# A change to a kernel

A Trainium2 kernel in raw Bass. Each change is traced through the code before it is run; then its result is given, and at the end why.

## The inputs

From the reference program:

~~~python
kernel_name = 'mk_flamingo_gated_d2_seqx_r4_2cfd16'
~~~

The reference program's inputs, by name, type and shape:

~~~text
x: float32 [4, 512, 512]
ctx_1024: float32 [4, 512, 256]
g_xattn: float32 [2]
g_ffn: float32 [2]
L0_xattn_Wq: float32 [128, 256]
L0_xattn_bq: float32 [128]
L0_xattn_Wk: float32 [128, 256]
L0_xattn_bk: float32 [128]
L0_ffn_Wg: float32 [8, 512, 512]
L0_ffn_Wu: float32 [8, 512, 512]
L0_ffn_Wd: float32 [8, 512, 512]
L0_ffn_Ga: float32 [2, 512, 64]
L0_ffn_Gb: float32 [2, 64, 512]
L0_ffn_Ua: float32 [2, 512, 64]
L0_ffn_Ub: float32 [2, 64, 512]
L0_ffn_Da: float32 [2, 512, 64]
L0_ffn_Db: float32 [2, 64, 512]
L0_ffn_Wr: float32 [512, 8]
L0_ffn_temperature: float32 [1]
L1_xattn_Wq: float32 [512, 512]
L1_xattn_bq: float32 [512]
L1_xattn_Wk: float32 [256, 512]
L1_xattn_bk: float32 [512]
L1_xattn_Wv: float32 [256, 512]
L1_xattn_bv: float32 [512]
L1_xattn_Wkv_dca: float32 [256, 1024]
L1_xattn_bkv_dca: float32 [1024]
L1_xattn_qn_w: float32 [32]
L1_xattn_qn_b: float32 [32]
L1_xattn_kn_w: float32 [32]
L1_xattn_kn_b: float32 [32]
L1_xattn_kn_dca_w: float32 [32]
L1_xattn_kn_dca_b: float32 [32]
L1_xattn_Wo: float32 [512, 512]
L1_xattn_bo: float32 [512]
L1_ffn_rms_weight: float32 [512]
L1_ffn_router_w: float32 [512, 8]
L1_ffn_w_gate: float32 [8, 512, 256]
L1_ffn_w_up: float32 [8, 512, 256]
L1_ffn_w_down: float32 [8, 256, 512]
L1_ffn_sw_gate: float32 [512, 256]
L1_ffn_sw_up: float32 [512, 256]
L1_ffn_sw_down: float32 [256, 512]
~~~

## The kernel

This version passes the check below. Parts that the changes do not touch are left out, as marked.

~~~python
import concourse.bass as bass
from concourse import mybir
from contextlib import ExitStack
LOWER = 0.5 - 0.28768207245178085
CENTER = 0.36787944117144233
class Queue:
    def __init__(self, name):
        self.name, self.items, self.count = name, [], 0
    def op(self, fn, *waits, inc=True):
        self.items.append((fn, waits, (self.name, 1) if inc else None))
        self.count += inc
        return (self.name, self.count)
    def replay(self, eng, sems):
        seen = {}
        for fn, waits, inc in self.items:
            for name, value in waits:
                if value > seen.get(name, 0):
                    eng.wait_ge(sems[name], value)
                    seen[name] = value
            ins = fn(eng) if fn else None
            if inc:
                ins.then_inc(sems[inc[0]], inc[1])
class Turns:
    def __init__(self, places):
        self.places, self.at, self.free, self.held = places, 0, [()] * len(places), [False] * len(places)
    def take(self):
        i = next(j % len(self.places) for j in range(self.at, self.at + len(self.places))
                 if not self.held[j % len(self.places)])
        self.at = i + 1
        self.held[i] = True
        return i, self.places[i], self.free[i]
    def release(self, i, *tokens):
        self.free[i], self.held[i] = tokens, False
def flamingo(nc, a, out):
    f32, f32r = mybir.dt.float32, mybir.dt.float32r
    ALU, ACT, X_ = mybir.AluOpType, mybir.ActivationFunctionType, mybir.AxisListType.X
    P = 128
    SCALE = 32.0 ** -0.5
    pe, act, dve, pool, sp = (Queue(n) for n in ("pe", "act", "dve", "pool", "sp"))
    streams = {}
    def dma(dst, src, stream, *waits):
        sp.items.append((lambda e: e.dma_start(dst, src), waits, (stream, 16)))
        streams[stream] = streams.get(stream, 0) + 16
        return (stream, streams[stream])
    keep = ExitStack()
    def tensors(stack):
        return lambda name, shape, dt=f32: stack.enter_context(nc.sbuf_tensor(name, shape, dt))
    sb = tensors(keep)
    PS = keep.enter_context(nc.psum_tensor("PS", [P, 8, 512], f32))
    X = sb("X", [P, 16, 512])
    ident = sb("ident", [P, P])
    TG = sb("TG", [P, 4])
    graw = sb("graw", [P, 4])
    tinv = sb("tinv", [P, 2])
    RANK = sb("RANK", [P, 8])
    mhalf = sb("mhalf", [P, 64])
    WT = sb("WT", [P, 16, 8])
    st = sb("st", [P, 16, 6])
    mv = sb("mv", [P, 16, 2])
    vv = sb("vv", [P, 64])
    yy = sb("yy", [P, 64])
    tt_ = sb("tt_", [P, 64])
    rw, rs = [], []
    def barrier():
        for q in (pe, act, dve, pool, sp):
            q.items.append((None, tuple((o.name, o.count) for o in (pe, act, dve, pool) if o is not q), None))
    for i in range(16):
        xl = dma(X[:, i, :], a["x"][i * P:(i + 1) * P, :], "ld_x")
    dma(graw[:, :], a["g"], "ld_c")
    cl = dma(tinv[:, 0:1], a["temp"], "ld_c")
    t = pool.op(lambda e: e.memset(ident[:, :], 0.0))
    t_id = pool.op(lambda e: e.affine_select(out=ident[:, :], in_=ident[:, :], compare_op=ALU.not_equal, fill=1.0,
                                             base=0, pattern=[[-1, P]], channel_multiplier=1), t)
    t_mh = pool.op(lambda e: e.memset(mhalf[:, :], -0.5))
    for i in range(8):
        t_rank = dve.op(lambda e, i=i: e.memset(RANK[:, i:i + 1], 8.0 - i))
    t_tg = act.op(lambda e: e.activation(TG[:, :], graw[:, :], ACT.Tanh), cl)
    t_ti = dve.op(lambda e: e.reciprocal(tinv[:, 1:2], tinv[:, 0:1]), cl)
    dve.items.append((None, (t_tg,), None))
    factors = Turns(list(range(4)))
    def rsqrt(var, eps, n, *waits):
        i, _, free = factors.take()
        v, y, w = (x[:, 16 * i:16 * i + n] for x in (vv, yy, tt_))
        t = pool.op(lambda e: e.tensor_scalar(v, var, eps, None, ALU.add), *waits)
        t = pool.op(lambda e: e.tensor_tensor(y, v, mhalf[:, 0:n], ALU.pow), t, *free)
        t = pool.op(lambda e: e.tensor_tensor(w, y, y, ALU.mult), t)
        t = pool.op(lambda e: e.tensor_tensor(w, w, v, ALU.mult), t)
        t = pool.op(lambda e: e.tensor_scalar(w, w, -0.5, 1.5, ALU.mult, ALU.add), t)
        return i, y, pool.op(lambda e: e.tensor_tensor(y, y, w, ALU.mult), t)
    def row_stats(ts, *waits):
        for i in ts:
            s = dve.op(lambda e, i=i: e.bn_stats(st[:, i, :], X[:, i, :]), *waits)
        for i in ts:
            s = dve.op(lambda e, i=i: e.bn_aggr(mv[:, i, :], st[:, i, :]), s)
        return s
    def transpose4(src, banks, *waits):
        i, bank, free = banks.take()
        def fn(e):
            for c in range(4):
                last = e.transpose(PS[:, bank, c * P:(c + 1) * P], src(c), ident[:, :])
            return last
        return i, bank, pe.op(fn, *waits, *free)
    def mm3(e, out_, a_, b_, start, stop):
        e.matmul(out_, a_[0], b_[0], start=start, stop=False)
        e.matmul(out_, a_[0], b_[1], start=False, stop=False)
        return e.matmul(out_, a_[1], b_[0], start=False, stop=stop)
    def both(pair, *index):
        return tuple(x[index] for x in pair)
    def pair_of(sb, name, shape):
        return tuple(sb(name + h, shape, f32r) for h in "hl")
    ALL = slice(None)
    def split(dst, src, q, *waits):
        th = act.op(lambda e: e.activation(dst[0], src, ACT.Copy), *waits)
        return th, q.op(lambda e: e.tensor_tensor(dst[1], src, dst[0].bitcast(f32), ALU.subtract), th)
    def row_tools(sb, tag, NW, wide):
        WK_ = [sb(f"wrk{tag}{i}", [P, 512]) for i in range(NW)]
        gsum = [sb(f"gsum{tag}{i}", [P, 4, 16]) for i in range(4)]
        rows, stats = Turns(WK_), Turns(gsum)
        def head_norm(src, t, dst, *free):
            s3 = src[:, :].rearrange("p (h d) -> p h d", d=32)
            gi, gs, gfree = stats.take()
            def b32(v):
                return v.unsqueeze(2).to_broadcast([P, 16, 32])
            t = dve.op(lambda e: e.tensor_reduce(gs[:, 0, :], s3, axis=X_, op=ALU.add), t, *gfree)
            t = dve.op(lambda e: e.tensor_scalar(gs[:, 1, :], gs[:, 0, :], 1.0 / 32, None, ALU.mult), t)
            t = wide.op(lambda e: e.tensor_tensor(s3, s3, b32(gs[:, 1, :]), ALU.subtract), t)
            yield
            if wide is pool:
                yield
            i, sq, fr = rows.take()
            t = act.op(lambda e: e.activation(sq[:, :], src[:, :], ACT.Square), t, *fr)
            yield
            t = dve.op(lambda e: e.tensor_reduce(gs[:, 2, :], sq[:, :].rearrange("p (h d) -> p h d", d=32),
                                                 axis=X_, op=ALU.add), t)
            rows.release(i, t)
            t = dve.op(lambda e: e.tensor_scalar(gs[:, 3, :], gs[:, 2, :], 1.0 / 32, None, ALU.mult), t)
            iq, y, t = rsqrt(gs[:, 3, :], 1e-6, 16, t)
            yield
            t = wide.op(lambda e: e.tensor_tensor(dst.rearrange("p (h d) -> p h d", d=32), s3, b32(y), ALU.mult),
                       t, *free)
            stats.release(gi, t)
            factors.release(iq, t)
            return t
        return rows, head_norm
    def rounds(*gens):
        gens = list(gens)
        while gens:
            gens = [g for g in gens if next(g, "done") != "done"]
    Kd = nc.dram_tensor("Kd", (4, 4, 2, P, 512), f32, kind="Internal").ap()
    Vd = nc.dram_tensor("Vd", (4, 512, 512), f32, kind="Internal").ap()
    lnp = sb("lnp", [P, 8])
    t_lnp = dma(lnp[:, :], a["lnp"], "ld_c2")
    ph = ExitStack()
    sb = tensors(ph)
    wqT, wkT = pair_of(sb, "wqT", [P, 2, P]), pair_of(sb, "wkT", [P, 2, P])
    bqk = sb("bqk", [P, 2])
    CT = [sb("CTa", [P, 2, 512])] * 2
    qT = [pair_of(sb, "qTa", [P, 512])] * 2
    kT = [pair_of(sb, "kTa", [P, 512])] * 2
    CY = [pair_of(sb, f"CY{i}", [P, 2, 768]) for i in range(2)]
    AT = [sb(f"ATa{i}", [P, 4, 512]) for i in range(2)]
    wraw = AT[1]
    ATT = pair_of(sb, "ATTa", [P, 4, 512])
    XN = [sb(f"XNa{i}", [P, 512]) for i in range(2)]
    XT = pair_of(sb, "XTa", [P, 4, 512])
    mx = sb("mxa", [P, 2, 16])
    sm = sb("sma", [P, 2, 16])
    wl = dma(bqk[:, :], a["bqk0"], "ld_a")
    for j, (dst, name) in enumerate(((wqT, "wqT0"), (wkT, "wkT0"))):
        wl = dma(wraw[:, j, 0:256].rearrange("p (c f) -> p c f", c=2), a[name].rearrange("(c p) f -> p c f", p=P), "ld_a")
    for j, dst in enumerate((wqT, wkT)):
        w_split = split(both(dst, ALL, ALL, ALL), wraw[:, j, 0:256].rearrange("p (c f) -> p c f", c=2), dve, wl)
    banks = Turns([0, 1, 2, 3, 4, 5])
    used_ct, used_qk, used_at, xn_free = [()], [()], [()] * 2, [()] * 2
    att_free = [()]
    s = row_stats(range(16), xl)
    iq0, rstd0, r0 = rsqrt(mv[:, :, 1], 1e-5, 16, s, t_mh)
    def load_ct(b):
        s_ = b % 2
        for c in range(2):
            ld = dma(CT[s_][:, c, :], a["ctxT"][b, c * P:(c + 1) * P, :], "ld_ct", *used_ct[0])
        for lo, to, n in ((0, 0, 512), (384, 512, 112), (496, 752, 16)):
            th, tl = split(both(CY[s_], ALL, ALL, slice(to, to + n)), CT[s_][:, :, lo:lo + n], dve, ld,
                           *cy_used[s_], *cy_free[s_], *t_zero)
        used_ct[0] = (tl,)
        cy_ready[b] = (th, tl)
        return cy_ready[b]
    t_zero, cy_ready = [], {}
    cy_used, cy_free = [()] * 2, [(), ()]
    for c in CY:
        for x in c:
            t_zero.append(pool.op(lambda e, x=x: e.memset(x[:, :, 624:752].bitcast(f32), 0.0)))
    def l0_front(b, ld):
        s_ = b % 2
        for j, (w, dst) in enumerate(((wqT, qT[s_]), (wkT, kT[s_]))):
            i, bank, free = banks.take()
            def fn(e, w=w, bank=bank):
                for c in range(2):
                    last = mm3(e, PS[:, bank, :], both(w, ALL, c), both(CY[s_], ALL, c, slice(0, 512)), c == 0, c == 1)
                return last
            t = pe.op(fn, *w_split, *ld, *free)
            cy_used[s_] = (t,)
            th = act.op(lambda e, j=j, dst=dst, bank=bank: e.activation(
                dst[0][:, :], PS[:, bank, :], ACT.Identity, bias=bqk[:, j:j + 1]), t, wl, *used_qk[0])
            tl = dve.op(lambda e, j=j, dst=dst, bank=bank: e.scalar_tensor_tensor(
                dst[1][:, :], PS[:, bank, :], bqk[:, j:j + 1], dst[0][:, :].bitcast(f32), ALU.add, ALU.subtract), th)
            banks.release(i, th, tl)
        yield
        for n in range(4):
            i, bank, free = banks.take()
            t = pe.op(lambda e, n=n, bank=bank: mm3(
                e, PS[:, bank, :], both(qT[s_], ALL, slice(n * P, (n + 1) * P)), both(kT[s_], ALL), True, True),
                th, tl, *free)
            used_qk[0] = (t,)
            k = b * 4 + n
            m = dve.op(lambda e, k=k, bank=bank: e.tensor_reduce(
                mx[:, 0, k:k + 1], PS[:, bank, :], axis=X_, op=ALU.max), t)
            m = dve.op(lambda e, k=k: e.tensor_scalar(mx[:, 1, k:k + 1], mx[:, 0, k:k + 1], -1.0, None, ALU.mult), m)
            ex = act.op(lambda e, k=k, n=n, bank=bank: e.activation(
                AT[s_][:, n, :], PS[:, bank, :], ACT.Exp, bias=mx[:, 1, k:k + 1],
                accum_out=sm[:, 0, k:k + 1]), m, *used_at[s_])
            banks.release(i, ex)
            yield
            r = dve.op(lambda e, k=k: e.reciprocal(sm[:, 1, k:k + 1], sm[:, 0, k:k + 1]), ex)
            at = dve.op(lambda e, k=k, n=n: e.tensor_scalar(
                AT[s_][:, n, :], AT[s_][:, n, :], sm[:, 1, k:k + 1], None, ALU.mult), r)
        l0_tok[b] = at
        yield
    def l0_back(b):
        s_ = b % 2
        at = l0_tok[b]
        tats, txt = [], []
        for n in range(4):
            k = b * 4 + n
            xn = dve.op(lambda e, k=k, n=n: e.tensor_scalar(
                XN[n % 2][:, :], X[:, k, :], mv[:, k, 0:1], rstd0[:, k:k + 1], ALU.subtract, ALU.mult),
                r0, *xn_free[n % 2])
            i, bank, t = transpose4(lambda c, n=n: XN[n % 2][:, c * P:(c + 1) * P], banks, xn, t_id)
            xn_free[n % 2] = (t,)
            txt += split(both(XT, ALL, ALL, slice(n * P, (n + 1) * P)),
                         PS[:, bank, :].rearrange("p (c t) -> p c t", c=4), dve, t, *att_free[0])
            banks.release(i, *txt[-2:])
            yield
        for c in range(4):
            i, bank, t = transpose4(lambda n, c=c: AT[s_][:, n, c * P:(c + 1) * P], banks, at)
            used_at[s_] = (t,)
            tats += split(both(ATT, ALL, c), PS[:, bank, :], dve, t, *att_free[0])
            banks.release(i, *tats[-2:])
            yield
        for n in range(4):
            k = b * 4 + n
            i, bank, free = banks.take()
            def fn(e, n=n, bank=bank):
                for c in range(4):
                    last = mm3(e, PS[:, bank, :], both(XT, ALL, c, slice(n * P, (n + 1) * P)), both(ATT, ALL, c),
                               c == 0, c == 3)
                return last
            t = pe.op(fn, *txt, *tats, *free)
            x_ = dve.op(lambda e, k=k, bank=bank: e.scalar_tensor_tensor(
                X[:, k, :], PS[:, bank, :], TG[:, 0:1], X[:, k, :], ALU.mult, ALU.add), t, t_tg)
            banks.release(i, x_)
            yield
        att_free[0] = (t,)
    WK, WV, WKd, WVd = (pair_of(sb, f"{n}1", [P, 2, 512]) for n in ("WK", "WV", "WKd", "WVd"))
    bk, bk3, bv, bv3 = (sb(f"{n}1", [P, 512]) for n in ("bk", "bk3", "bv", "bv3"))
    KN = [sb("KN", [P, 4, 512])] * 2
    VO = [sb(f"VO{i}", [P, 512]) for i in range(2)]
    KH = [sb(f"KH{i}", [P, 512], f32r) for i in range(2)]
    KL = [sb(f"KL{i}", [P, 512], f32r) for i in range(2)]
    rows, head_norm = row_tools(sb, "a", 7, dve)
    w_free = list(w_split)
    for j, (dst, name) in enumerate(((WK, "WK1"), (WV, "WV1"), (WKd, "WKd1"), (WVd, "WVd1"))):
        raw = wraw[:, 2 * (j % 2):2 * (j % 2) + 2, :]
        t = dma(raw, a[name].rearrange("(c p) f -> p c f", p=P), f"ld_wr{j % 2}", *w_free[-4:])
        w_free += split(both(dst, ALL, ALL, ALL), raw, dve, t)
    for dst, name in ((bk, "bk1"), (bk3, "bk31"), (bv, "bv1"), (bv3, "bv31")):
        wl1 = dma(dst[:, :], a[name], "ld_w1")
    used_at[1] = tuple(w_free)
    Kb = Turns([6, 7])
    kn_free, vo_free, kh_free = [()], [(), ()], [(), ()]
    def keys_values(b):
        s_ = b % 2
        def key_tile(n):
            i, bank, free = Kb.take()
            t = project_tile(n, WK, WKd, bank, free)
            wi, wk, fr = rows.take()
            bias = bk3 if n == 3 else bk
            t = dve.op(lambda e: e.tensor_tensor(wk[:, :], PS[:, bank, :], bias[:, :], ALU.add), t, *fr)
            Kb.release(i, t)
            kn_t[n] = yield from head_norm(wk, t, KN[s_][:, n, :], *kn_free[0])
            rows.release(wi, kn_t[n])
        def value_tile(n):
            i, bank, free = Kb.take()
            t = project_tile(n, WV, WVd, bank, free)
            vo, bias = VO[n % 2], bv3 if n == 3 else bv
            t = dve.op(lambda e: e.tensor_tensor(vo[:, :], PS[:, bank, :], bias[:, :], ALU.add), t, *vo_free[n % 2])
            Kb.release(i, t)
            vo_free[n % 2] = (dma(Vd[b, n * P:(n + 1) * P, :], vo[:, :], f"st_v{n % 2}", t),)
            yield
        def project_tile(n, w, wd, bank, free):
            prods = [(w, n * P if n < 3 else 512, c) for c in range(2)]
            if n == 3:
                prods += [(wd, 640, c) for c in range(2)]
            def fn(e):
                for j, (w_, o, c) in enumerate(prods):
                    last = mm3(e, PS[:, bank, :], both(CY[s_], ALL, c, slice(o, o + P)), both(w_, ALL, c),
                               j == 0, j == len(prods) - 1)
                return last
            t = pe.op(fn, wl1, *w_free, *cy_ready[b], *free)
            cy_free[s_] = (t,)
            return t
        def key_group(g):
            i, bank, t = transpose4(lambda n: KN[s_][:, n, g * P:(g + 1) * P], Kb, *kn_t)
            kn_free[0] = (t,)
            wi, wk, fr = rows.take()
            for lo, hi, p in ((0, 496, 2), (496, 512, 4)):
                ty = dve.op(lambda e, lo=lo, hi=hi, p=p: e.tensor_scalar(
                    wk[:, lo:hi], PS[:, bank, lo:hi], lnp[:, p:p + 1], lnp[:, p + 1:p + 2],
                    ALU.mult, ALU.add), t, t_lnp, *fr)
            Kb.release(i, ty)
            kh, kl = KH[g % 2], KL[g % 2]
            th = act.op(lambda e: e.activation(kh[:, :], wk[:, :], ACT.Copy), ty, *kh_free[g % 2])
            yield
            tl = pool.op(lambda e: e.tensor_tensor(
                kl[:, :], wk[:, :], kh[:, :].bitcast(f32), ALU.subtract), th, *kh_free[g % 2])
            rows.release(wi, tl)
            dma(Kd[b, g, 0], kh[:, :].bitcast(f32), f"st_k{g % 2}", th)
            kh_free[g % 2] = (dma(Kd[b, g, 1], kl[:, :].bitcast(f32), f"st_k{g % 2}", tl),)
            yield
        kn_t = [None] * 4
        active = []
        for n in range(4):
            active += [key_tile(n), value_tile(n)]
            active = [x for x in active if next(x, "done") != "done"]
            yield
        while active:
            active = [x for x in active if next(x, "done") != "done"]
            yield
        for g in range(4):
            yield from key_group(g)
    l0_tok, kv_done = {}, []
    def l0_all():
        ld = load_ct(0)
        yield from l0_front(0, ld)
        for b in range(4):
            back = l0_back(b)
            if b < 3:
                while b - 1 not in kv_done and b >= 1:
                    yield
                front = l0_front(b + 1, load_ct(b + 1))
                while front or back:
                    if front and next(front, "done") == "done":
                        front = None
                    if back and next(back, "done") == "done":
                        back = None
                    yield
            else:
                yield from back
    def kv_all():
        yield
        for b in range(4):
            while b not in cy_ready:
                yield
            yield from keys_values(b)
            kv_done.append(b)
    rounds(l0_all(), kv_all())
    factors.release(iq0, ("dve", dve.count))
    kv_stored = [(n, streams[n]) for n in ("st_v0", "st_v1", "st_k0", "st_k1")]
    barrier()
    ph.close()
    def router_top2(sc, mask, k, m_, *waits):
        sh = [P, 16, 8]
        def bc(v):
            return v[:, :].unsqueeze(2).to_broadcast(sh)
        rk = RANK[:, :].unsqueeze(1).to_broadcast(sh)
        t = waits
        for r in range(2):
            t = dve.op(lambda e: e.tensor_reduce(m_[:, :], sc[:, :, :], axis=X_, op=ALU.max), *t)
            t = dve.op(lambda e: e.tensor_tensor(k[:, :, :], sc[:, :, :], bc(m_), ALU.is_equal), t)
            t = dve.op(lambda e: e.tensor_tensor(k[:, :, :], k[:, :, :], rk, ALU.mult), t, t_rank)
            t = dve.op(lambda e: e.tensor_reduce(m_[:, :], k[:, :, :], axis=X_, op=ALU.max), t)
            t = dve.op(lambda e: e.tensor_tensor(k[:, :, :], k[:, :, :], bc(m_), ALU.is_equal), t)
            if r == 0:
                t = dve.op(lambda e: e.tensor_copy(mask[:, :, :], k[:, :, :]), t)
                t = (dve.op(lambda e: e.scalar_tensor_tensor(
                    sc[:, :, :], k[:, :, :], -10.0, sc[:, :, :], ALU.mult, ALU.add), t),)
            else:
                t = dve.op(lambda e: e.tensor_tensor(mask[:, :, :], mask[:, :, :], k[:, :, :], ALU.add), t)
        return t
    def moe(L, F, experts, n_router, weigh, scaled, lora):
        ph = ExitStack()
        sb = tensors(ph)
        NF = F // P
# ... lines 394 to 396 left out
        HH = sb(f"HH{L}", [P, 4, 2048], f32r)
        HL = sb(f"HL{L}", [P, 4, 2048], f32r)
        W = {"g": [sb(f"Wg{L}{h}", [P, 4, F], f32r) for h in "hl"],
             "u": [sb(f"Wu{L}{h}", [P, 4, F], f32r) for h in "hl"],
             "d": [sb(f"Wd{L}{h}", [P, NF, 512], f32r) for h in "hl"]}
        STG = [sb(f"STG{L}{i}", [P, 4 * F]) for i in range(2)]
        SG = sb(f"SG{L}", [P, NF, 512])
        MT = [sb(f"MT{L}{i}", [P, 512]) for i in range(2)]
        MH = sb(f"MH{L}", [P, NF, 512], f32r)
        ML = sb(f"ML{L}", [P, NF, 512], f32r)
        RH = sb(f"RH{L}", [P, 4, 8], f32r)
        RL = sb(f"RL{L}", [P, 4, 8], f32r)
        RR = sb(f"RR{L}", [P, 4, 8])
        if scaled:
            rmsw = sb(f"rmsw{L}", [P, 4])
            rl = dma(rmsw[:, :], a["rmsw"], f"ld_r{L}")
        if lora:
            LA = sb(f"LA{L}", [64, 512])
            LB = sb(f"LB{L}", [64, 512])
        banks = Turns(list(range(8)))
        rl = dma(RR[:, :, :], a[f"router{L}"].rearrange("(c p) e -> p c e", p=P), f"ld_r{L}")
        rh = act.op(lambda e: e.activation(RH[:, :, :], RR[:, :, :], ACT.Copy), rl)
        rlo = dve.op(lambda e: e.tensor_tensor(RL[:, :, :], RR[:, :, :], RH[:, :, :].bitcast(f32), ALU.subtract), rh)
        slot_free = {"g": (), "u": (), "d": ()}
        ready = {}
        stage_free = [(), ()]
        lora_free = [()]
        nst = [0]
        def prep(e_, which):
# ... lines 426 to 430 left out
            src = experts[e_][which]
            cols = F if which in "gu" else 512
            t = dma(stg[:, :].rearrange("p (c f) -> p c f", f=cols), src.rearrange("(c p) f -> p c f", p=P),
                    f"ld_s{L}{s_}", *stage_free[s_])
            if lora and e_ < 2:
                dma(LA[:, :], a[f"lora_{which}a"][e_], f"ld_l{L}", *lora_free[0])
                tl = dma(LB[:, :], a[f"lora_{which}b"][e_], f"ld_l{L}", *lora_free[0])
                for c in range(4):
                    i, bank, free = banks.take()
                    tm = pe.op(lambda e, c=c, bank=bank: e.matmul(
                        PS[:, bank, :], LA[:, c * P:(c + 1) * P], LB[:, :], start=True, stop=True), tl, *free)
                    td = dve.op(lambda e, c=c, bank=bank, stg=stg: e.tensor_tensor(
                        stg[:, c * 512:(c + 1) * 512], PS[:, bank, :], stg[:, c * 512:(c + 1) * 512], ALU.add), tm, t)
# ... lines 444 to 454 left out
        iq, rstd, r = rsqrt(mv[:, :, 1], 1e-5, 16, s)
# ... lines 456 to 463 left out
        xn_free = [(), ()]
# ... lines 465 to 487 left out
        i, bank, free = banks.take()
        def fn(e):
            for k in range(16):
                for c in range(4):
                    for j, (h, w) in enumerate(((HH, RH), (HH, RL), (HL, RH))):
                        last = e.matmul(PS[:, bank, k * 8:k * 8 + 8], h[:, c, k * P:(k + 1) * P], w[:, c, :],
                                        start=c == 0 and j == 0, stop=c == 3 and j == 2)
            return last
# ... lines 496 to 502 left out
        def gate(e_, j):
            wh, wl_ = W["g"]
            for f in range(NF):
                i, bank, free = banks.take()
                def fn(e, f=f, bank=bank):
                    for c in range(4):
                        rh_, rl_ = (h[:, c, j * 512:(j + 1) * 512] for h in (HH, HL))
                        fs = slice(f * P, (f + 1) * P)
                        e.matmul(PS[:, bank, :], wh[:, c, fs], rh_, start=c == 0, stop=False)
                        e.matmul(PS[:, bank, :], wh[:, c, fs], rl_, start=False, stop=False)
                        last = e.matmul(PS[:, bank, :], wl_[:, c, fs], rh_, start=False, stop=c == 3)
                    return last
# ... lines 515 to 520 left out
        def up(e_, j):
            wh, wl_ = W["u"]
            for f in range(NF):
                i, bank, free = banks.take()
                def fn(e, f=f, bank=bank):
                    for c in range(4):
                        rh_, rl_ = (h[:, c, j * 512:(j + 1) * 512] for h in (HH, HL))
                        fs = slice(f * P, (f + 1) * P)
                        e.matmul(PS[:, bank, :], wh[:, c, fs], rh_, start=c == 0, stop=False)
                        e.matmul(PS[:, bank, :], wh[:, c, fs], rl_, start=False, stop=False)
                        last = e.matmul(PS[:, bank, :], wl_[:, c, fs], rh_, start=False, stop=c == 3)
                    return last
# ... lines 533 to 545 left out
        def down(e_, j, final):
            wh, wl_ = W["d"]
            for q in range(4):
                i, bank, free = banks.take()
                def fn(e, q=q, bank=bank):
                    for f in range(NF):
                        mh, ml = (m[:, f, q * P:(q + 1) * P] for m in (MH, ML))
                        e.matmul(PS[:, bank, :], mh, wh[:, f, :], start=f == 0, stop=False)
                        e.matmul(PS[:, bank, :], mh, wl_[:, f, :], start=False, stop=False)
                        last = e.matmul(PS[:, bank, :], ml, wh[:, f, :], start=False, stop=f == NF - 1)
                    return last
                waits = [w for f in range(NF) for w in m_t[f]]
                t = pe.op(fn, *ready[e_, "d"], *waits, *free)
                k = 4 * j + q
                w = WT[:, k, e_:e_ + 1] if e_ < n_router else TG[:, 3:4]
# ... lines 561 to 587 left out
    def bc8(v):
        return v[:, :].unsqueeze(2).to_broadcast([P, 16, 8])
    def weigh0(lg, t):
        z, s_, w, fb, k, mask = rw
# ... lines 592 to 623 left out
        z, s_, w, fb, k, mask = rw
# ... lines 625 to 642 left out
    sb = tensors(ph)
    NPB = 3
    Wq, Wo = pair_of(sb, "Wq1", [P, 4, 512]), pair_of(sb, "Wo1", [P, 4, 512])
    bq, bt = (sb(f"{n}1", [P, 512]) for n in ("bq", "bt"))
    XS = pair_of(sb, "XS1", [P, 4, 512])
    QN = [sb(f"QN1{i}", [P, 4, 512]) for i in range(2)]
    V = [sb(f"V1{i}", [P, 4, 512]) for i in range(2)]
    TH = [sb("TH", [P, 512], f32r)]
    TL = [sb("TL", [P, 512], f32r)]
    QS = [sb(f"QS{i}", [96, 4, 512], f32r) for i in range(2)]
    KS = [sb(f"KS{i}", [96, 4, 512], f32r) for i in range(2)]
    Pt = [sb(f"Pt{i}", [P, 2, 512]) for i in range(NPB)]
    PT = [sb(f"PT{i}", [P, 2, 512]) for i in range(2)]
    CX = pair_of(sb, "CX1", [P, 4, 512])
    mxs = sb("mxs", [P, 4, 2, 4])
    ssum = sb("ssum", [P, 4, 6])
    RS = [sb(f"RS1{i}", [P, 4, 2, 4]) for i in range(2)]
    rows, head_norm = row_tools(sb, "b", 7, pool)
    w2 = []
    for raw, dst, name in ((V[1], Wq, "Wq1"), (QN[1], Wo, "Wo1")):
        t = dma(raw[:, :, :], a[name].rearrange("(c p) f -> p c f", p=P), "ld_w2" + name)
        w2 += split(both(dst, ALL, ALL, ALL), raw[:, :, :], dve, t)
    for dst, name in ((bq, "bq1"), (bt, "bo1")):
# ... lines 666 to 677 left out
    def xrows(b):
# ... lines 679 to 686 left out
        wi, wk, fr = rows.take()
        for n in range(5):
# ... lines 689 to 694 left out
            if n:
                i, bank, t = transpose4(lambda c, wk=last[1]: wk[:, c * P:(c + 1) * P], Mb, last[2])
                rows.release(last[0], t)
                def drain(n=n - 1, i=i, bank=bank, t=t):
                    ts = split(both(XS, ALL, ALL, slice(n * P, (n + 1) * P)),
                               PS[:, bank, :].rearrange("p (c t) -> p c t", c=4), dve, t, *free_of["xt"])
                    xs_t.extend(ts)
                    Mb.release(i, *ts)
# ... lines 703 to 707 left out
    def queries(b):
        tok["v", b] = dma(V[b % 2][:, :, :], Vd[b].rearrange("(n p) f -> p n f", p=P), f"ld_v{b % 2}",
                          *kv_stored, *v_free[b % 2])
        for n in range(4):
# ... lines 712 to 718 left out
            free_of["xt"] = (t,)
            def drain(n=n, i=i, bank=bank, t=t):
                wi, wk, fr = rows.take()
                td = dve.op(lambda e: e.tensor_tensor(wk[:, :], PS[:, bank, :], bq[:, :], ALU.add), t, *fr)
                Mb.release(i, td)
                norms.append(norm_tile(b, n, wi, wk, td))
            drains.append(drain)
            yield "stop"
    def norm_tile(b, n, wi, wk, td):
        td = yield from head_norm(wk, td, QN[b % 2][:, n, :], *free_of[f"qn{b % 2}"])
        rows.release(wi, td)
        tok["qn", b] = td
        if n == 3:
            tok["full", b] = True
    def stacks(b, g):
        s_ = g % 2
# ... lines 735 to 737 left out
        i, bank, t = transpose4(lambda n: QN[b % 2][:, n, g * P:(g + 1) * P], Tb, tok["qn", b])
        if g == 3:
            free_of[f"qn{b % 2}"] = (t,)
        wi, wk, fr = rows.take()
        ty = act.op(lambda e: e.activation(
            wk[:, :], PS[:, bank, :], ACT.Identity, bias=lnp[:, 1:2], scale=lnp[:, 0:1]), t, t_lnp, *fr)
        Tb.release(i, ty)
        TH_, TL_ = TH[0], TL[0]
        yield
        th = act.op(lambda e: e.activation(TH_[:, :], wk[:, :], ACT.Copy), ty, *free_of["th"])
        yield
        tl = pool.op(lambda e: e.tensor_tensor(
            TL_[:, :], wk[:, :], TH_[:, :].bitcast(f32), ALU.subtract), th, *free_of["th"])
# ... lines 751 to 760 left out
    def scores(n):
        b, g, q, pr = units[n]
        s_, m = g % 2, n % 4
        i, bk_, free = Sb.take()
        def fn(e):
            for j in range(2):
                last = e.matmul(PS[:, bk_[j], :], QS[s_][:, 2 * pr + j, q * P:(q + 1) * P],
                                KS[s_][:, 2 * pr + j, :], start=True, stop=True)
            return last
# ... lines 770 to 778 left out
    def exponentials(n):
        m, pb = n % 4, Pt[n % NPB]
        t1, i, b0, old = tok["max", n]
        for j in range(2):
            act.op(lambda e, j=j: e.activation(
                pb[:, j, 0:496], PS[:, b0 + j, 0:496], ACT.Exp, bias=mxs[:, m, 1, j:j + 1], scale=SCALE,
                accum_out=ssum[:, m, j:j + 1]), t1, *p_free[n % NPB], *old)
            te = act.op(lambda e, j=j: e.activation(
                pb[:, j, 496:512], PS[:, b0 + j, 496:512], ACT.Exp, bias=mxs[:, m, 1, 2 + j:3 + j], scale=SCALE,
                accum_out=ssum[:, m, 2 + j:3 + j]), t1)
        Sb.release(i, te)
        tok["exp", n] = te
# ... lines 791 to 830 left out
    def mix(n):
# ... lines 832 to 835 left out
        i, bank, free = tok["cx"]
        def fn(e):
            for c in range(4):
                for j in range(2):
                    h = 2 * pr + j
                    last = e.matmul(PS[32 * h:32 * h + 32, bank, q * P:(q + 1) * P],
                                    V[b % 2][:, c, (4 * g + h) * 32:(4 * g + h) * 32 + 32],
                                    pt[:, j, c * P:(c + 1) * P], start=c == 0, stop=c == 3,
                                    tile_position=(0, 32 * h))
            return last
        t = pe.op(fn, tok["pt", n, 0], tok["pt", n, 1], tok["v", b], *free)
        pt_free[n % 2] = (t,)
        if (q, pr) == (3, 1):
# ... lines 849 to 852 left out
            if g == 3:
                v_free[b % 2] = (t,)
    def mixed(b, g, wi, wk, t):
        while b and ("projected", b - 1) not in tok:
            yield
        ts = split(both(CX, ALL, g), wk[:, :], pool, t, *free_of["cx"])
        rows.release(wi, *ts)
        tok["cxt", b] = ts
    def project(b):
        for n in range(4):
# ... lines 863 to 871 left out
            if n == 3:
                free_of["cx"] = (t,)
            def drain(n=n, k=4 * b + n, i=i, bank=bank, t=t, tb=tb):
                if n == 3:
                    tok["projected", b] = True
                t_ = dve.op(lambda e: e.scalar_tensor_tensor(
                    X[:, k, :], PS[:, bank, :], TG[:, 1:2], X[:, k, :], ALU.mult, ALU.add), t, tb)
                Mb.release(i, t_)
            drains.append(drain)
            yield "stop"
    def drain_all():
        while drains:
            drains.pop(0)()
# ... lines 885 to 891 left out
    rounds(stacks(0, 0))
    def advance(gens, times=1):
        for _ in range(times):
            while gens:
                y = next(gens[0], "done")
                if y == "stop":
                    return
                if y != "done":
                    break
                gens.pop(0)
    def finish(gens):
        while gens:
            drain_all()
            advance(gens)
        drain_all()
# ... lines 907 to 952 left out
    sems = {n: keep.enter_context(nc.semaphore("s_" + n)) for n in ("pe", "act", "dve", "pool", *streams)}
# ... lines 954 to 956 left out
        def _(eng):
            sp.replay(eng, sems)
            eng.wait_ge(sems["st_out"], streams["st_out"])
        @block.tensor
        def _(eng):
            pe.replay(eng, sems)
        @block.scalar
        def _(eng):
            act.replay(eng, sems)
        @block.vector
        def _(eng):
            dve.replay(eng, sems)
        @block.gpsimd
        def _(eng):
            pool.replay(eng, sems)
def kernel(**inputs):
# ... lines 973 to 976 left out
    def rows(x, n=128):
        return np.broadcast_to(x.reshape(1, -1), (n, x.size))
    def per_head(x):
        return np.stack([x[..., 0:32], x[..., 32:64]])
# ... lines 981 to 1012 left out
    aps = {n[3:]: nc.dram_tensor(n, x.shape, mybir.dt.from_np(x.dtype), kind="ExternalInput").ap()
           for n, x in arrays.items()}
    out = nc.dram_tensor("out_0", (2048, 512), mybir.dt.float32, kind="ExternalOutput").ap()
# ... lines 1016 to 1019 left out
~~~

## The check

Each version is built for the chip and then run in the instruction-level simulator with its race detector on. The run must end, and the outputs must be finite and agree with the reference within bounds. A version can fail by a data race, a semaphore race, a deadlock, NaN or inf, wrong values, a read of memory that it has not written, or a refusal by the build. The simulator fills memory that was never written with NaN and refuses most reads of bytes that still belong to an earlier tile.

## Change 1, to the kernel above

~~~diff
--- before.py
+++ after.py
@@ -64,8 +64,6 @@
     def barrier():
         for q in (pe, act, dve, pool, sp):
             q.items.append((None, tuple((o.name, o.count) for o in (pe, act, dve, pool) if o is not q), None))
-    for i in range(16):
-        xl = dma(X[:, i, :], a["x"][i * P:(i + 1) * P, :], "ld_x")
     dma(graw[:, :], a["g"], "ld_c")
     cl = dma(tinv[:, 0:1], a["temp"], "ld_c")
     t = pool.op(lambda e: e.memset(ident[:, :], 0.0))
@@ -165,117 +163,164 @@
     XT = pair_of(sb, "XTa", [P, 4, 512])
     mx = sb("mxa", [P, 2, 16])
     sm = sb("sma", [P, 2, 16])
-    wl = dma(bqk[:, :], a["bqk0"], "ld_a")
-    for j, (dst, name) in enumerate(((wqT, "wqT0"), (wkT, "wkT0"))):
-        wl = dma(wraw[:, j, 0:256].rearrange("p (c f) -> p c f", c=2), a[name].rearrange("(c p) f -> p c f", p=P), "ld_a")
-    for j, dst in enumerate((wqT, wkT)):
-        w_split = split(both(dst, ALL, ALL, ALL), wraw[:, j, 0:256].rearrange("p (c f) -> p c f", c=2), dve, wl)
-    banks = Turns([0, 1, 2, 3, 4, 5])
-    used_ct, used_qk, used_at, xn_free = [()], [()], [()] * 2, [()] * 2
-    att_free = [()]
-    s = row_stats(range(16), xl)
-    iq0, rstd0, r0 = rsqrt(mv[:, :, 1], 1e-5, 16, s, t_mh)
+    WK, WV, WKd, WVd = (pair_of(sb, f"{n}1", [P, 2, 512]) for n in ("WK", "WV", "WKd", "WVd"))
+    bk, bk3, bv, bv3 = (sb(f"{n}1", [P, 512]) for n in ("bk", "bk3", "bv", "bv3"))
+    nmr = sb("nmr", [P, 16])
     def load_ct(b):
+        for c in range(2):
+            ct_loaded[b] = dma(CT[0][:, c, :], a["ctxT"][b, c * P:(c + 1) * P, :], "ld_ct", *used_ct[0])
+    def split_ct(b):
         s_ = b % 2
-        for c in range(2):
-            ld = dma(CT[s_][:, c, :], a["ctxT"][b, c * P:(c + 1) * P, :], "ld_ct", *used_ct[0])
         for lo, to, n in ((0, 0, 512), (384, 512, 112), (496, 752, 16)):
-            th, tl = split(both(CY[s_], ALL, ALL, slice(to, to + n)), CT[s_][:, :, lo:lo + n], dve, ld,
+            th, tl = split(both(CY[s_], ALL, ALL, slice(to, to + n)), CT[0][:, :, lo:lo + n], dve, ct_loaded[b],
                            *cy_used[s_], *cy_free[s_], *t_zero)
         used_ct[0] = (tl,)
         cy_ready[b] = (th, tl)
-        return cy_ready[b]
+        if b < 3:
+            load_ct(b + 1)
+    used_ct, used_qk, used_at, xn_free = [()], [()], [()] * 2, [()] * 2
+    att_free, ct_loaded = [()], {}
+    wl = dma(bqk[:, :], a["bqk0"], "ld_a")
+    for j, (dst, name) in enumerate(((wqT, "wqT0"), (wkT, "wkT0"))):
+        wl = dma(XN[j][:, 0:256].rearrange("p (c f) -> p c f", c=2), a[name].rearrange("(c p) f -> p c f", p=P), "ld_a")
+    load_ct(0)
+    raws = [AT[1][:, 0:2, :], AT[1][:, 2:4, :], AT[0][:, 0:2, :], AT[0][:, 2:4, :]]
+    big = ((WK, "WK1"), (WV, "WV1"), (WKd, "WKd1"), (WVd, "WVd1"))
+    raw_loaded = [dma(raw, a[name].rearrange("(c p) f -> p c f", p=P), f"ld_wr{j}")
+                  for j, (raw, (dst, name)) in enumerate(zip(raws, big))]
+    for dst, name in ((bk, "bk1"), (bk3, "bk31"), (bv, "bv1"), (bv3, "bv31")):
+        wl1 = dma(dst[:, :], a[name], "ld_w1")
+    xl = [dma(X[:, i, :], a["x"][i * P:(i + 1) * P, :], "ld_x") for i in range(16)]
+    for j, dst in enumerate((wqT, wkT)):
+        w_split = split(both(dst, ALL, ALL, ALL), XN[j][:, 0:256].rearrange("p (c f) -> p c f", c=2), dve, wl)
+    xn_free[:] = [tuple(w_split)] * 2
+    banks = Turns([0, 1, 2, 3, 4, 5])
     t_zero, cy_ready = [], {}
     cy_used, cy_free = [()] * 2, [(), ()]
     for c in CY:
         for x in c:
             t_zero.append(pool.op(lambda e, x=x: e.memset(x[:, :, 624:752].bitcast(f32), 0.0)))
-    def l0_front(b, ld):
-        s_ = b % 2
+    split_ct(0)
+    w_free = []
+    for raw, (dst, name), t in zip(raws, big, raw_loaded):
+        w_free += split(both(dst, ALL, ALL, ALL), raw, dve, t)
+    used_at[:] = [tuple(w_free)] * 2
+    first = {}
+    def stats():
+        for i in range(16):
+            t = row_stats([i], xl[i])
+            if i % 2:
+                yield
+        first["slot"], first["rstd"], r = rsqrt(mv[:, :, 1], 1e-5, 16, t, t_mh)
+        t = dve.op(lambda e: e.tensor_tensor(nmr[:, :], mv[:, :, 0], first["rstd"], ALU.mult), r)
+        first["ready"] = dve.op(lambda e: e.tensor_scalar(nmr[:, :], nmr[:, :], -1.0, None, ALU.mult), t)
+        yield
+    def l0_front(b):
+        s_, made = b % 2, []
         for j, (w, dst) in enumerate(((wqT, qT[s_]), (wkT, kT[s_]))):
             i, bank, free = banks.take()
             def fn(e, w=w, bank=bank):
                 for c in range(2):
                     last = mm3(e, PS[:, bank, :], both(w, ALL, c), both(CY[s_], ALL, c, slice(0, 512)), c == 0, c == 1)
                 return last
-            t = pe.op(fn, *w_split, *ld, *free)
-            cy_used[s_] = (t,)
+            made.append((i, bank, pe.op(fn, *w_split, *cy_ready[b], *free)))
+        cy_used[s_] = (made[1][2],)
+        yield
+        for j, dst in enumerate((qT[s_], kT[s_])):
+            i, bank, t = made[j]
             th = act.op(lambda e, j=j, dst=dst, bank=bank: e.activation(
                 dst[0][:, :], PS[:, bank, :], ACT.Identity, bias=bqk[:, j:j + 1]), t, wl, *used_qk[0])
             tl = dve.op(lambda e, j=j, dst=dst, bank=bank: e.scalar_tensor_tensor(
-                dst[1][:, :], PS[:, bank, :], bqk[:, j:j + 1], dst[0][:, :].bitcast(f32), ALU.add, ALU.subtract), th)
+                dst[1][:, :], PS[:, bank, :], bqk[:, j:j + 1], dst[0][:, :].bitcast(f32), ALU.add, ALU.subtract),
+                th, *used_qk[0])
             banks.release(i, th, tl)
         yield
-        for n in range(4):
-            i, bank, free = banks.take()
-            t = pe.op(lambda e, n=n, bank=bank: mm3(
-                e, PS[:, bank, :], both(qT[s_], ALL, slice(n * P, (n + 1) * P)), both(kT[s_], ALL), True, True),
-                th, tl, *free)
-            used_qk[0] = (t,)
-            k = b * 4 + n
-            m = dve.op(lambda e, k=k, bank=bank: e.tensor_reduce(
-                mx[:, 0, k:k + 1], PS[:, bank, :], axis=X_, op=ALU.max), t)
-            m = dve.op(lambda e, k=k: e.tensor_scalar(mx[:, 1, k:k + 1], mx[:, 0, k:k + 1], -1.0, None, ALU.mult), m)
-            ex = act.op(lambda e, k=k, n=n, bank=bank: e.activation(
-                AT[s_][:, n, :], PS[:, bank, :], ACT.Exp, bias=mx[:, 1, k:k + 1],
-                accum_out=sm[:, 0, k:k + 1]), m, *used_at[s_])
-            banks.release(i, ex)
-            yield
-            r = dve.op(lambda e, k=k: e.reciprocal(sm[:, 1, k:k + 1], sm[:, 0, k:k + 1]), ex)
-            at = dve.op(lambda e, k=k, n=n: e.tensor_scalar(
-                AT[s_][:, n, :], AT[s_][:, n, :], sm[:, 1, k:k + 1], None, ALU.mult), r)
+        got, done = {}, {}
+        for m in range(6):
+            if 2 <= m:
+                n = m - 2
+                k = b * 4 + n
+                r = dve.op(lambda e, k=k: e.reciprocal(sm[:, 1, k:k + 1], sm[:, 0, k:k + 1]), done[n])
+                at = act.op(lambda e, k=k, n=n: e.activation(
+                    AT[s_][:, n, :], AT[s_][:, n, :], ACT.Copy, scale=sm[:, 1, k:k + 1]), r)
+            if 1 <= m < 5:
+                n = m - 1
+                i, bank, t = got[n]
+                k = b * 4 + n
+                t = dve.op(lambda e, k=k, bank=bank: e.tensor_reduce(
+                    mx[:, 0, k:k + 1], PS[:, bank, :], axis=X_, op=ALU.max), t)
+                t = dve.op(lambda e, k=k: e.tensor_scalar(mx[:, 1, k:k + 1], mx[:, 0, k:k + 1], -1.0, None, ALU.mult), t)
+                done[n] = act.op(lambda e, k=k, n=n, bank=bank: e.activation(
+                    AT[s_][:, n, :], PS[:, bank, :], ACT.Exp, bias=mx[:, 1, k:k + 1],
+                    accum_out=sm[:, 0, k:k + 1]), t, *used_at[s_])
+                banks.release(i, done[n])
+            if m < 4:
+                i, bank, free = banks.take()
+                got[m] = i, bank, pe.op(lambda e, n=m, bank=bank: mm3(
+                    e, PS[:, bank, :], both(qT[s_], ALL, slice(n * P, (n + 1) * P)), both(kT[s_], ALL), True, True),
+                    th, tl, *free)
+                used_qk[0] = (got[m][2],)
+            yield
         l0_tok[b] = at
-        yield
     def l0_back(b):
         s_ = b % 2
-        at = l0_tok[b]
         tats, txt = [], []
+        def normal(n):
+            k = b * 4 + n
+            return act.op(lambda e, k=k, n=n: e.activation(
+                XN[n % 2][:, :], X[:, k, :], ACT.Identity, bias=nmr[:, k:k + 1], scale=first["rstd"][:, k:k + 1]),
+                first["ready"], *xn_free[n % 2])
+        def row(n, xn):
+            i, bank, t = transpose4(lambda c: XN[n % 2][:, c * P:(c + 1) * P], banks, xn, t_id)
+            xn_free[n % 2] = (t,)
+            def drain():
+                txt.extend(split(both(XT, ALL, ALL, slice(n * P, (n + 1) * P)),
+                                 PS[:, bank, :].rearrange("p (c t) -> p c t", c=4), dve, t, *att_free[0]))
+                banks.release(i, *txt[-2:])
+            return drain
+        def weights(c):
+            i, bank, t = transpose4(lambda n: AT[s_][:, n, c * P:(c + 1) * P], banks, l0_tok[b])
+            used_at[s_] = (t,)
+            def drain():
+                tats.extend(split(both(ATT, ALL, c), PS[:, bank, :], dve, t, *att_free[0]))
+                banks.release(i, *tats[-2:])
+            return drain
+        xn = normal(0)
+        yield
         for n in range(4):
-            k = b * 4 + n
-            xn = dve.op(lambda e, k=k, n=n: e.tensor_scalar(
-                XN[n % 2][:, :], X[:, k, :], mv[:, k, 0:1], rstd0[:, k:k + 1], ALU.subtract, ALU.mult),
-                r0, *xn_free[n % 2])
-            i, bank, t = transpose4(lambda c, n=n: XN[n % 2][:, c * P:(c + 1) * P], banks, xn, t_id)
-            xn_free[n % 2] = (t,)
-            txt += split(both(XT, ALL, ALL, slice(n * P, (n + 1) * P)),
-                         PS[:, bank, :].rearrange("p (c t) -> p c t", c=4), dve, t, *att_free[0])
-            banks.release(i, *txt[-2:])
+            drain = row(n, xn)
+            if n < 3:
+                xn = normal(n + 1)
+            yield
+            drain()
+        while b not in l0_tok:
             yield
         for c in range(4):
-            i, bank, t = transpose4(lambda n, c=c: AT[s_][:, n, c * P:(c + 1) * P], banks, at)
-            used_at[s_] = (t,)
-            tats += split(both(ATT, ALL, c), PS[:, bank, :], dve, t, *att_free[0])
-            banks.release(i, *tats[-2:])
-            yield
+            drain = weights(c)
+            yield
+            drain()
+        yield
         for n in range(4):
             k = b * 4 + n
             i, bank, free = banks.take()
-            def fn(e, n=n, bank=bank):
-                for c in range(4):
-                    last = mm3(e, PS[:, bank, :], both(XT, ALL, c, slice(n * P, (n + 1) * P)), both(ATT, ALL, c),
-                               c == 0, c == 3)
-                return last
-            t = pe.op(fn, *txt, *tats, *free)
+            for h in range(2):
+                def fn(e, h=h, n=n, bank=bank):
+                    for c in (2 * h, 2 * h + 1):
+                        last = mm3(e, PS[:, bank, :], both(XT, ALL, c, slice(n * P, (n + 1) * P)),
+                                   both(ATT, ALL, c), c == 0, c == 3)
+                    return last
+                t = pe.op(fn, *txt, *tats, *free)
+                if n == 3 and h:
+                    att_free[0] = (t,)
+                yield
             x_ = dve.op(lambda e, k=k, bank=bank: e.scalar_tensor_tensor(
                 X[:, k, :], PS[:, bank, :], TG[:, 0:1], X[:, k, :], ALU.mult, ALU.add), t, t_tg)
             banks.release(i, x_)
-            yield
-        att_free[0] = (t,)
-    WK, WV, WKd, WVd = (pair_of(sb, f"{n}1", [P, 2, 512]) for n in ("WK", "WV", "WKd", "WVd"))
-    bk, bk3, bv, bv3 = (sb(f"{n}1", [P, 512]) for n in ("bk", "bk3", "bv", "bv3"))
     KN = [sb("KN", [P, 4, 512])] * 2
     VO = [sb(f"VO{i}", [P, 512]) for i in range(2)]
     KH = [sb(f"KH{i}", [P, 512], f32r) for i in range(2)]
     KL = [sb(f"KL{i}", [P, 512], f32r) for i in range(2)]
     rows, head_norm = row_tools(sb, "a", 7, dve)
-    w_free = list(w_split)
-    for j, (dst, name) in enumerate(((WK, "WK1"), (WV, "WV1"), (WKd, "WKd1"), (WVd, "WVd1"))):
-        raw = wraw[:, 2 * (j % 2):2 * (j % 2) + 2, :]
-        t = dma(raw, a[name].rearrange("(c p) f -> p c f", p=P), f"ld_wr{j % 2}", *w_free[-4:])
-        w_free += split(both(dst, ALL, ALL, ALL), raw, dve, t)
-    for dst, name in ((bk, "bk1"), (bk3, "bk31"), (bv, "bv1"), (bv3, "bv31")):
-        wl1 = dma(dst[:, :], a[name], "ld_w1")
-    used_at[1] = tuple(w_free)
     Kb = Turns([6, 7])
     kn_free, vo_free, kh_free = [()], [(), ()], [(), ()]
     def keys_values(b):
@@ -285,7 +330,8 @@
             t = project_tile(n, WK, WKd, bank, free)
             wi, wk, fr = rows.take()
             bias = bk3 if n == 3 else bk
-            t = dve.op(lambda e: e.tensor_tensor(wk[:, :], PS[:, bank, :], bias[:, :], ALU.add), t, *fr)
+            yield
+            t = dve.op(lambda e: e.tensor_tensor(wk[:, :], PS[:, bank, :], bias[:, :], ALU.add), t, wl1, *fr)
             Kb.release(i, t)
             kn_t[n] = yield from head_norm(wk, t, KN[s_][:, n, :], *kn_free[0])
             rows.release(wi, kn_t[n])
@@ -293,7 +339,8 @@
             i, bank, free = Kb.take()
             t = project_tile(n, WV, WVd, bank, free)
             vo, bias = VO[n % 2], bv3 if n == 3 else bv
-            t = dve.op(lambda e: e.tensor_tensor(vo[:, :], PS[:, bank, :], bias[:, :], ALU.add), t, *vo_free[n % 2])
+            yield
+            t = dve.op(lambda e: e.tensor_tensor(vo[:, :], PS[:, bank, :], bias[:, :], ALU.add), t, wl1, *vo_free[n % 2])
             Kb.release(i, t)
             vo_free[n % 2] = (dma(Vd[b, n * P:(n + 1) * P, :], vo[:, :], f"st_v{n % 2}", t),)
             yield
@@ -306,17 +353,18 @@
                     last = mm3(e, PS[:, bank, :], both(CY[s_], ALL, c, slice(o, o + P)), both(w_, ALL, c),
                                j == 0, j == len(prods) - 1)
                 return last
-            t = pe.op(fn, wl1, *w_free, *cy_ready[b], *free)
+            t = pe.op(fn, *w_free, *cy_ready[b], *free)
             cy_free[s_] = (t,)
             return t
         def key_group(g):
             i, bank, t = transpose4(lambda n: KN[s_][:, n, g * P:(g + 1) * P], Kb, *kn_t)
             kn_free[0] = (t,)
+            yield
             wi, wk, fr = rows.take()
             for lo, hi, p in ((0, 496, 2), (496, 512, 4)):
-                ty = dve.op(lambda e, lo=lo, hi=hi, p=p: e.tensor_scalar(
-                    wk[:, lo:hi], PS[:, bank, lo:hi], lnp[:, p:p + 1], lnp[:, p + 1:p + 2],
-                    ALU.mult, ALU.add), t, t_lnp, *fr)
+                ty = act.op(lambda e, lo=lo, hi=hi, p=p: e.activation(
+                    wk[:, lo:hi], PS[:, bank, lo:hi], ACT.Identity, bias=lnp[:, p + 1:p + 2], scale=lnp[:, p:p + 1]),
+                    t, t_lnp, *fr)
             Kb.release(i, ty)
             kh, kl = KH[g % 2], KL[g % 2]
             th = act.op(lambda e: e.activation(kh[:, :], wk[:, :], ACT.Copy), ty, *kh_free[g % 2])
@@ -333,38 +381,40 @@
             active += [key_tile(n), value_tile(n)]
             active = [x for x in active if next(x, "done") != "done"]
             yield
+        while None in kn_t:
+            active = [x for x in active if next(x, "done") != "done"]
+            yield
+        for g in range(4):
+            active += [key_group(g)]
+            active = [x for x in active if next(x, "done") != "done"]
+            yield
         while active:
             active = [x for x in active if next(x, "done") != "done"]
             yield
-        for g in range(4):
-            yield from key_group(g)
     l0_tok, kv_done = {}, []
     def l0_all():
-        ld = load_ct(0)
-        yield from l0_front(0, ld)
+        yield from l0_front(0)
+        while "ready" not in first:
+            yield
         for b in range(4):
-            back = l0_back(b)
+            gens = [l0_back(b)]
             if b < 3:
                 while b - 1 not in kv_done and b >= 1:
+                    gens[:] = [g for g in gens if next(g, "done") != "done"]
                     yield
-                front = l0_front(b + 1, load_ct(b + 1))
-                while front or back:
-                    if front and next(front, "done") == "done":
-                        front = None
-                    if back and next(back, "done") == "done":
-                        back = None
-                    yield
-            else:
-                yield from back
+                split_ct(b + 1)
+                gens.append(l0_front(b + 1))
+            while gens:
+                gens[:] = [g for g in gens if next(g, "done") != "done"]
+                yield
     def kv_all():
-        yield
         for b in range(4):
             while b not in cy_ready:
                 yield
             yield from keys_values(b)
             kv_done.append(b)
-    rounds(l0_all(), kv_all())
-    factors.release(iq0, ("dve", dve.count))
+    rounds(l0_all(), stats(), kv_all())
+    factors.release(first["slot"], ("dve", dve.count), ("act", act.count))
     kv_stored = [(n, streams[n]) for n in ("st_v0", "st_v1", "st_k0", "st_k1")]
     barrier()
     ph.close()
~~~

### Trace

1. The hunks, in order.
   - Hunk 1 removes the sixteen `X` loads on `ld_x` from the start.
   - Hunk 2a moves the declarations of `WK..WVd` and `bk..bv3` earlier and adds `nmr` [128,16].
   - Hunk 2b splits `load_ct` into `load_ct` and `split_ct`. The raw wq/wk land in `XN[0]`, `XN[1]`. The four big raws land in halves of `AT[1]` and `AT[0]`, on `ld_wr0..3`.
   - Hunk 2c makes `xl` a list of sixteen tokens on `ld_x`, and a new generator `stats` consumes them one at a time.
   - Hunk 2d pipelines `l0_front` and `l0_back`. XN normalisation and AT scaling go to ScalarE, and the mix matmuls come in two halves per bank.
   - Hunks 3 to 5 add yields and `wl1` waits in `key_tile` and `value_tile`, and drop `wl1` from `project_tile`.
   - Hunk 6 has `key_group` scale on ScalarE with a yield after the transpose. Hunk 7 overlaps the groups, reorders `l0_all`, and adds an act token to the factor release.

2. Raw wq/wk. `wl` is the third DMA on `ld_a`: bqk is 16, wq 32, wk 48. Both splits wait for 48, which is the full total. Nothing on that stream is awaited at a smaller value. `xn_free[:] = [tuple(w_split)] * 2` holds the j=1 tokens. The j=0 readers precede them on ScalarE and VectorE, whose queues are strict FIFO, and the counts cover them. The first `normal(0)` waits on them. Closed.

3. Big raws. `ld_wr0..3` carry 16 each, so each split waits for its own complete semaphore. AT is next written by `done[n]` (Exp) with `*used_at[s_]`, and `used_at[:] = [tuple(w_free)] * 2` covers both tiles. For batch 0 that includes WKd and WVd, read from `AT[0]`. Closed.

4. Context. `load_ct(0)` puts two DMAs on `ld_ct`, to 32, and `split_ct(0)` waits for 32. Its last `tl` waits for its `th`, and `load_ct(1)` waits on that `tl`, so the next increments begin only after 32 has arrived and been used. Then 64, 96 and 128 follow in the same way. For CY, `split_ct(2)` rewrites `CY[0]`. It follows `0 in kv_done` and waits on `cy_used[0]`, `cy_free[0]` and the memsets. Closed by `*cy_used[s_], *cy_free[s_], *t_zero`.

5. The x loads. The producer is `xl = [dma(X[:, i, :], ..., "ld_x") for i in range(16)]`. No waits are passed, so SP issues all sixteen back to back. Each adds 16 to the one semaphore, and the list is ("ld_x",16), ("ld_x",32), ..., ("ld_x",256).
   The consumer is `t = row_stats([i], xl[i])`. For i=0 VectorE does wait_ge(ld_x,16) and then bn_stats of `X[:,0,:]`. For i=7 it waits for 128, and for i=15 for 256.
   Can 16 be reached while tile 0 is incomplete? The Trainium skill on DMA says that an HWDGE copy of 128 partitions runs on 16 SDMA engines. Each posts +1 after its own share, and completion is not FIFO per issuing engine. It warns that two in-flight DMAs sharing a semaphore let `wait sem >= 16*(k+1)` pass early.
   With engine 15 slow on load 0 and engine 0 already through load 1, the sum is 15+1=16, while eight partitions of `X[:,0,:]` are still unwritten.

6. Does anything else order these? Every other wait before the first bn_stats on VectorE is on `ld_a`, `ld_c`, `ld_ct`, `ld_wr*`, act or pool. None names `ld_x`, and an earlier DMA on another stream proves nothing about load 0. The removed line was `s = row_stats(range(16), xl)` with xl at 256, the sum of every increment, which only full completion can give. The fifteen smaller waits are new. Only i=15, at 256, is unambiguous. The threshold 16 can be met by increments of load 0 or load 1, so the finding is an ambiguous semaphore wait, with a possible early read of X behind it.

7. Statistics after that. `nmr` is written from `mv[:, :, 0]` and `first["rstd"]` after `r`, then negated after `t`, giving -mean*rstd. ScalarE Identity with that bias and scale equals (x-mean)*rstd. `normal` waits on `first["ready"]`, which comes after the wait for 256. Its reads of X are therefore ordered.

8. `l0_front`. `made` holds two banks across one yield. In the m loop, m=0 takes a bank, m=1 releases it after Exp and takes another, and m=5 only scales row 3. With at most one held by `l0_back`, six banks suffice. The added `*used_qk[0]` on `tl` guards the low halves. Scaling by `ACT.Copy, scale=sm[...]` waits on the reciprocal `r`, which waits on the Exp and its accumulator. `l0_tok[b]` is the last ScalarE token, and it covers the earlier rows by FIFO.

9. `l0_back`. `row(n, xn)` is issued before `normal(n+1)`, which writes the other XN. `normal(2)` waits on the transpose of row 0. The mix halves run c=0,1 with start at c=0, then c=2,3 with stop at c=3, in one held bank. Interleaved PE work is in other banks, so its start flags leave these bits alone. `x_` waits on the second half. `att_free` is set at n=3, h=1, before the next back begins.

10. `Kb` has banks 6 and 7. In one pass key 0 and value 0 hold both. In the next pass the `active` list steps the old pair first, each releasing before key 1 and value 1 take. Does `key_group` starve? Group g releases before g+1 takes, in list order. All value tiles have released by the time `None in kn_t` is false. `bk` and the other biases are read after `wl1` = 64, the stream total. No cycle appears.

11. The factor slot of `stats` stays held until the end, leaving three for `head_norm`, each held for one yield. The release names the dve and act counts, covering the new ScalarE readers of rstd. `nmr` adds 64 bytes per partition, and the moved tensors add nothing.

12. Weighing. The rest of the pipeline closes at its waits. The remaining fault is step 5, which exists on every build: fifteen waits on `ld_x` below its total, with sixteen unordered DMAs incrementing it. The first to be met is wait_ge 16 on VectorE. A race detector should report it as a semaphore race before any value matters. A less strict detector that treats one queue's DMAs as ordered would let it through. The forecast is a semaphore race.

Verdict before the run: it fails with a semaphore race (chance of passing: 12 in 100).

### Result

The version failed with a semaphore race.

~~~text
SemaphoreRace: DVE (I-16590) waits for semaphore $113 s_ld_x >= 16, which can be met by SP (I-68) (incremented it to 16) and also by SP (I-83) (incremented it to 256): on hardware the wait may pass after either.
~~~

## Trying a fix

Steps 5 and 6 found this: DVE's `bn_stats` wait on `s_ld_x >= 16` can be met by SP I-68's increment to 16 or I-83's to 256, because sixteen unordered loads share `ld_x`. A per-tile stream makes each count complete and keeps `stats` incremental.

~~~diff
--- before.py
+++ after.py
@@ -191,5 +191,5 @@
     for dst, name in ((bk, "bk1"), (bk3, "bk31"), (bv, "bv1"), (bv3, "bv31")):
         wl1 = dma(dst[:, :], a[name], "ld_w1")
-    xl = [dma(X[:, i, :], a["x"][i * P:(i + 1) * P, :], "ld_x") for i in range(16)]
+    xl = [dma(X[:, i, :], a["x"][i * P:(i + 1) * P, :], f"ld_xr{i}") for i in range(16)]
     for j, dst in enumerate((wqT, wkT)):
         w_split = split(both(dst, ALL, ALL, ALL), XN[j][:, 0:256].rearrange("p (c f) -> p c f", c=2), dve, wl)
~~~

Each of the sixteen semaphores receives one load's 16, so no other load can meet its wait, and all sixteen waits precede `first["ready"]`. The cost is fifteen more semaphores; those of the left-out phases likely leave room. A later fault hidden by this early stop is the larger risk, though the overlapped banks, row buffers and stores appear closed. Chance of passing: 86 in 100.

The patched version passed the check.

The run confirms that one semaphore per tile removes the race and that no later fault stops this version, which was not run on a chip. The patch cures the fault, gives up no overlap and adds no order; it spends fifteen more semaphores. The forecast's room for them rested on the left-out phases and was a guess, which the accepted build bears out. The printed code shows no other place to mend.

## Why change 1 failed

The rule is in the Trainium skill on DMA: up to 16 engines add their +1 independently, so a count reached on a shared semaphore shows that its loads have landed only when no uncounted load can supply part of it. Before the change every `bn_stats` waited for that total, 256 = 16 × 16.

A chip could be harmed: the page reports stale reads of this kind on trn2, where 15 increments from load 0 and 1 from load 1 would make 16 while part of tile 0 has not landed.

The trace in hindsight. The forecast was right. Steps 5 and 6 decided it.

Step 6 names more streams than the code has in "Every other wait before the first bn_stats on VectorE is on `ld_a`, `ld_c`, `ld_ct`, `ld_wr*`, act or pool". `split` passes `*waits` only to its ScalarE op, and its second op waits on `th`. VectorE's own earlier waits are therefore on `ld_c` and act only. The finding stands. Step 1 miscounts the hunks: the diff has six, the scaling of `key_group` on ScalarE is in the fifth, and the overlap of the groups, `l0_all` and the factor release are in the sixth.

The first result settles step 12's doubt: this checker does not treat the increments of these sixteen DMAs of one queue on `ld_x` as ordered. The pass of the patched version agrees with step 12 that the rest of the pipeline closes at its waits.

To carry over. When one wait for a batch of DMAs is split into waits per tile, check for each wait that every increment it does not count is ordered after the wait, or after the increments it does count; otherwise give that DMA a semaphore of its own.
